# A change to a kernel

A Trainium2 kernel in raw Bass. Each change is traced through the code before it is run; then its result is given, and at the end why.

## The inputs

From the reference program:

~~~python
kernel_name = 'mk_gnn_preln_d2_gnn_r64_ec29e5'
~~~

The reference program's inputs, by name, type and shape:

~~~text
x: float32 [100000, 160]
src: int32 [25000]
dst: int32 [25000]
edge_attr_4: float32 [25000, 4]
edge_attr_8: float32 [25000, 8]
node_vec1: float32 [100000, 1]
L0_gnn_sc_w0: float32 [64, 64]
L0_gnn_sc_w1: float32 [32, 32]
L0_gnn_lin1_w0: float32 [64, 64]
L0_gnn_lin1_w1: float32 [32, 32]
L0_gnn_fc_w1: float32 [8, 64]
L0_gnn_fc_w2: float32 [64, 192]
L0_gnn_lin2_w0: float32 [96, 64]
L0_gnn_lin2_w1: float32 [96, 32]
L0_gnn_lin3_w: float32 [96, 1]
L1_gnn_W1: float32 [64, 64]
L1_gnn_W2: float32 [32, 64]
L1_gnn_W3: float32 [64, 32]
L1_gnn_W4: float32 [32, 32]
L1_gnn_W5: float32 [32, 32]
L1_gnn_Ws: float32 [64, 64]
L1_gnn_Wv: float32 [32, 32]
~~~

## The kernel

This version passes the check below. Parts that the changes do not touch are left out, as marked.

~~~python
from contextlib import ExitStack
import concourse.bass as bass
from concourse import mybir
P = 128
GD = 8
GQ = 4
D = 160
DS, DU, DV = 64, 32, 96
XW = D + 1
EW = 6
SW = 8
CW = D + 1
# ... lines 13 to 16 left out
W_WS, W_WVK, W_WV, W_WVA, W_WVB, W_END = 2211, 2275, 2371, 2403, 2499, 2595
U_C, U_A, U_D, U_B = 0, 32, 97, 193
U_SEG = 2 * P
class At:
    def __init__(self, i, c, period=4):
        self.i, self.c, self.period = i + c // period, c % period, period
    def __add__(self, n):
        return At(self.i, self.c + n, self.period)
    def __sub__(self, n):
        return At(self.i, self.c - n, self.period)
    def times(self, m, plus=0):
        return self.i * (self.period * m) + (self.c * m + plus)
    def over(self, k, m=1, plus=0):
        return self.i * (self.period // k * m) + (self.c // k * m + plus)
    def mod(self, k):
        return self.c % k
    def within(self, count):
        return not isinstance(self.i, int) or 0 <= self.i * self.period + self.c < count
def wait(eng, sem, value):
    if not (isinstance(value, int) and value <= 0):
        eng.wait_ge(sem, value)
def gnn_kernel(nc, xa, src, dst, number, edges_in, scalars_in, scalars_t_in, wpack, out):
    f32, i32 = mybir.dt.float32, mybir.dt.int32
    ALU, ACT, AX = mybir.AluOpType, mybir.ActivationFunctionType, mybir.AxisListType
    N = xa.shape[0]
    T = src.shape[1]
    Q = T // GQ
    UROWS = P * GD
    U = -(-N // UROWS)
    assert U == 2 * Q and Q % 4 == 1 and Q >= 13
# ... lines 47 to 50 left out
    dst_tab = scratch("dst_tab", (Q, P, GQ), i32)
# ... lines 52 to 62 left out
    CH = GQ * P
    dst_c = dst.rearrange("p t -> (p t)").rearrange("(b f) -> b f", f=CH)
    number_c = number.rearrange("p t -> (p t)").rearrange("(b f) -> b f", f=CH)
    row_q = row_tab.rearrange("(q c) p -> q (c p)", c=GQ)
    ed_q = edges.rearrange("p (q c) f -> q p (c f)", c=GQ)
    NU = U - 1
    x_u = xa[0:NU * UROWS, :].rearrange("(u p g) f -> u p (g f)", p=P, g=GD)
    o_u = out[0:NU * UROWS, :].rearrange("(u p g) f -> u p (g f)", p=P, g=GD)
    h_u = h1_all[0:NU * UROWS, :].rearrange("(u p g) f -> u p (g f)", p=P, g=GD)
    x_l = xa[N - UROWS:N, :].rearrange("(p g) f -> p (g f)", p=P)
    o_l = out[N - UROWS:N, :].rearrange("(p g) f -> p (g f)", p=P)
    h_l = h1_all[N - UROWS:N, :].rearrange("(p g) f -> p (g f)", p=P)
    with ExitStack() as ctx:
# ... lines 76 to 86 left out
        wp = sb("wp", [P, W_END])
# ... lines 88 to 90 left out
        t_src = sb("t_src", [P, T], i32)
# ... lines 92 to 101 left out
        minus_half = sb("minus_half", [P, GD])
        ones = sb("ones", [P, P])
        falls = sb("falls", [P, T])
        fall = sb("fall", [P, 1])
        unsorted = sb("unsorted", [P, 1], i32)
        k_dst = sb("k_dst", [P, GQ], i32)
        k_src = sb("k_src", [P, GQ], i32)
        k_num = sb("k_num", [P, GQ])
        k_ed = sb("k_ed", [P, GQ, EW])
        k_sc = sb("k_sc", [P, GQ, SW])
        k_row = sb("k_row", [P, CH], i32)
        k_rnum = sb("k_rnum", [P, CH])
        k_less = sb("k_less", [P, GQ])
        k_rank = sb("k_rank", [P, GQ])
        k_tile = sb("k_tile", [P, GQ])
        k_pos = sb("k_pos", [P, GQ])
# ... lines 118 to 124 stand in the diff
        sq1, sq2 = four("sq1", [P, GD]), two("sq2", [P, GD])
        m21, m22 = four("m21", [P, GD]), two("m22", [P, GD])
        neg1, neg2 = four("neg1", [P, GD]), two("neg2", [P, GD])
        var1, var2 = four("var1", [P, GD]), two("var2", [P, GD])
        inv1, inv2 = four("inv1", [P, GD]), two("inv2", [P, GD])
        scl1, nmr2 = four("scl1", [P, GD]), two("nmr2", [P, GD])
        hb = two("hb", [P, GD * P])
        hr = two("hr", [P, GD * 32])
        hT = two("hT", [P, 512])
        hR = two("hR", [P, P])
        x1 = two("x1", [P, GD * D])
        h1 = two("h1", [P, GD * D])
        yo = two("yo", [P, GD * D])
        i_src = two("i_src", [P, GQ], i32)
        i_dst = four("i_dst", [P, GQ], i32)
        i_put = two("i_put", [P, GQ], i32)
        q_key = two("q_key", [P, 2 * GQ])
        q_row = two("q_row", [P, GQ * P])
# ... lines 143 to 145 left out
        same = two("same", [P, GQ * P])
        carry = two("carry", [P, GQ * P])
        x_e = two("x_e", [P, GQ * XW])
# ... lines 149 to 159 left out
        x_q = [x_all[:, i * GQ * XW:(i + 1) * GQ * XW] for i in range(4)]
# ... lines 161 to 173 left out
        s_w = sem("weights_loaded")
        s_tab_in = sem("edge_tables_loaded")
# ... lines 176 to 181 left out
        s_tab_out = sem("tables_stored")
# ... lines 183 to 199 left out
        k_tab = sem("sorted_tables_loaded")
# ... lines 201 to 204 left out
        d_in = [sem(f"x_loaded{i}") for i in range(4)]
# ... lines 206 to 212 left out
        d_x1 = sem("dense_x1_ready")
        d_ln2 = sem("dense_moments2")
        d_h1 = sem("dense_h1_ready")
        d_y = sem("dense_y_ready")
        d_sth = sem2("dense_h1_stored")
        d_sto = sem2("dense_out_stored")
        e_ix = sem2("p1_index_loaded")
        e_tb = sem2("p1_tables_loaded")
        e_scl = sem("p1_scale_ready")
        e_g = sem2("p1_source_rows")
        e_ln = sem("p1_moments")
        e_relu = sem("p1_h_ready")
        e_sc = sem("p1_selectors_ready")
# ... lines 226 to 241 left out
        r_ix = [sem(f"p2_index_loaded{i}") for i in range(4)]
        r_px = sem2("p2_put_loaded")
        r_cv = [sem(f"p2_sums_loaded{i}") for i in range(4)]
        r_g = [sem(f"p2_node_rows{i}") for i in range(4)]
# ... lines 246 to 260 left out
        r_put = sem2("p2_h1_scattered")
        r_sty = sem2("p2_y_stored")
        m_ix = sem2("p3_index_loaded")
        m_px = sem2("p3_put_loaded")
        m_tb = sem2("p3_tables_loaded")
        m_y = sem2("p3_y_loaded")
        m_g = sem2("p3_h1_rows")
        m_sc = sem("p3_selectors_ready")
# ... lines 269 to 273 left out
        m_vx = sem("p3_outer_part_ready")
        m_v = sem("p3_message_ready")
        m_seg = sem("p3_sum_done")
        m_tot = sem("p3_sum_copied")
        m_o = sem("p3_out_ready")
        m_put = sem2("p3_out_scattered")
        m_z = sem("p3_first_carry_cleared")
        def x3(t, w, g):
            return t[:, :].rearrange("p (g f) -> p g f", g=g, f=w)
        def ed(par, t, a, b):
            return q_ed[par][:, t * EW + a:t * EW + b]
        def bc_mid(ap, n):
            return ap.unsqueeze(1).to_broadcast([P, n, ap.shape[1]])
        def bc_last(ap, n):
# ... lines 288 to 300 stand in the diff
            with sp.If(sp.value_load(unsorted[0:1, 0:1], min_val=0, max_val=1) > 0):
                sp.wait_ge(s_rows, 32)
                with sp.Fori(0, Q) as a:
                    sp.wait_ge(k_go, a + 1)
                    sp.dma_start(k_dst[:, :], dst.rearrange("p (q c) -> q p c", c=GQ)[a]).then_inc(k_own, 16)
                    sp.dma_start(k_src[:, :], src.rearrange("p (q c) -> q p c", c=GQ)[a]).then_inc(k_own, 16)
                    sp.dma_start(k_num[:, :], number.rearrange("p (q c) -> q p c", c=GQ)[a]).then_inc(k_own, 16)
                    sp.dma_start(k_ed[:, :, :], edges_in.rearrange("p (q c) f -> q p c f", c=GQ)[a]).then_inc(k_own, 16)
                    sp.dma_start(k_sc[:, :, :], scalars_in.rearrange("p (q c) f -> q p c f", c=GQ)[a]).then_inc(k_own, 16)
                    with sp.Fori(0, Q) as b:
                        sp.wait_ge(k_step, a * (Q * 6) + b * 6 + 1)
                        sp.dma_start(k_row[:, :], dst_c[b].partition_broadcast(P)).then_inc(k_chunk, 16)
                        sp.dma_start(k_rnum[:, :], number_c[b].partition_broadcast(P)).then_inc(k_chunk, 16)
                sp.wait_ge(k_go, Q + 1)
                sp.dma_start(t_src[:, :], src_sorted).then_inc(k_tab, 16)
                sp.dma_start(t_dst[:, :], dst_sorted).then_inc(k_tab, 16)
                sp.dma_start(t_next[0:P - 1, :], dst_sorted[1:P, :]).then_inc(k_tab, 16)
                sp.dma_start(t_next[P - 1:P, 0:T - 1], dst_sorted[0:1, 1:T]).then_inc(k_tab, 16)
                sp.dma_start(t_prev[P - 1:P, 1:T], dst_sorted[P - 1:P, 0:T - 1]).then_inc(k_tab, 16)
# ... lines 320 to 326 left out
            sp.dma_start(src_tab.rearrange("q p c -> p q c"), t_src[:, :].rearrange("p (q c) -> p q c", c=GQ)).then_inc(s_tab_out, 16)
            sp.dma_start(dst_tab.rearrange("q p c -> p q c"), t_gat[:, :].rearrange("p (q c) -> p q c", c=GQ)).then_inc(s_tab_out, 16)
# ... lines 329 to 339 left out
            def x_load(u, last=False):
                wait(sp, d_x1, u.times(4, -12))
                sp.dma_start(x_in[u.mod(4)], x_l if last else x_u[u.times(1)]).then_inc(d_in[u.mod(4)], 16)
            def dense_store(u, last=False):
                j = u.mod(2)
                if last:
                    sp.wait_ge(d_sth[1 - j], 16 * (U // 2))
                    sp.wait_ge(d_sto[1 - j], 16 * (U // 2))
                sp.wait_ge(d_h1, u.times(2, 2))
                sp.dma_start(h_l if last else h_u[u.times(1)], h1[j][:, :]).then_inc(d_sth[j], 16)
                sp.wait_ge(d_y, u.times(2, 2))
                sp.dma_start(o_l if last else o_u[u.times(1)], yo[j][:, :]).then_inc(d_sto[j], 16)
            def p1_load(q):
                j = q.mod(2)
                wait(sp, e_g[j], q.over(2, 64))
                sp.dma_start(i_src[j][:, :], src_tab[q.times(1)]).then_inc(e_ix[j], 16)
                wait(sp, n_mm, q.times(1, -1))
                sp.dma_start(q_sct[j][:, :], scalars_t[q.times(1)]).then_inc(n_in[j], 16)
            def p1_tables(q):
                j = q.mod(2)
                wait(sp, e_v, q.times(GQ, -GQ))
                sp.dma_start(q_key[j][:, :], key_tab[q.times(1)]).then_inc(e_tb[j], 16)
                sp.dma_start(q_ed[j][:, :], ed_q[q.times(1)]).then_inc(e_tb[j], 16)
                sp.dma_start(q_row[j][:, :], row_q[q.times(1)].partition_broadcast(P)).then_inc(e_tb[j], 16)
# ... lines 364 to 372 stand in the diff
                if v.mod(2) == 1 and q.within(Q):
                    p1_tables(q)
                if (v - 4).within(U):
                    dense_store(v - 4, laststore)
                if v.mod(2) == 1 and (q - 2).within(Q):
                    p1_store(q - 2)
            p1_load(At(0, 0, 2))
            for v in range(4):
                step(At(0, v))
# ... lines 382 to 394 stand in the diff
            def p2_put(q):
                j = q.mod(2)
                wait(sp, r_put[j], q.over(2, 64))
                sp.dma_start(i_put[j][:, :], put_tab[q.times(1)]).then_inc(r_px[j], 16)
            def p2_store(q):
# ... lines 400 to 406 stand in the diff
                if (v - 5).within(Q):
                    p2_put(v - 5)
                if (v - 6).within(Q):
                    p2_store(v - 6)
            for v in range(8):
                p2_step(At(0, v))
            with sp.Fori(2, Q // 4) as i:
                for c in range(4):
# ... lines 415 to 423 stand in the diff
                sp.dma_start(i_src[j][:, :], src_tab[q.times(1)]).then_inc(m_ix[j], 16)
            def p3_tables(q):
                j = q.mod(2)
                wait(sp, m_v, q.times(GQ, -GQ))
                sp.dma_start(q_key[j][:, :], key_tab[q.times(1)]).then_inc(m_tb[j], 16)
                sp.dma_start(q_ed[j][:, :], ed_q[q.times(1)]).then_inc(m_tb[j], 16)
                sp.dma_start(q_row[j][:, :], row_q[q.times(1)].partition_broadcast(P)).then_inc(m_tb[j], 16)
            def p3_y(q):
                j = q.mod(2)
                wait(sp, m_o, q.times(GQ, -GQ))
                sp.dma_start(x1[j][:, 0:GQ * D], y_tab[q.times(1)]).then_inc(m_y[j], 16)
                wait(sp, m_put[j], q.over(2, 64))
                sp.dma_start(i_put[j][:, :], put_tab[q.times(1)]).then_inc(m_px[j], 16)
# ... lines 437 to 442 stand in the diff
            p3_y(At(0, 1, 2))
            with sp.Fori(1, (Q - 1) // 2) as i:
                for c in range(2):
                    p3_load(At(i, c, 2) + 1)
                    p3_tables(At(i, c, 2))
                    p3_y(At(i, c, 2))
            p3_tables(At(0, Q - 1, 2))
            p3_y(At(0, Q - 1, 2))
            for j in range(2):
                sp.wait_ge(m_put[j], 64 * ((Q + 1 - j) // 2))
        @block.gpsimd
        def _(pool):
            nc.gpsimd.memset(t_next[:, :], N + 5).then_inc(s_fill, 1)
            nc.gpsimd.memset(t_prev[:, :], -1).then_inc(s_fill, 1)
# ... lines 457 to 463 left out
            def gather(rows, into, width, index, signal):
                pool.sem_inc(s_turn, 1)
                for t in range(GQ):
                    nc.gpsimd.indirect_dma_start(
                        into[:, t * width:(t + 1) * width], None, rows,
                        bass.IndirectOffsetOnAxis(ap=index[:, t:t + 1], axis=0)).then_inc(signal, 16)
            def scatter_tile(rows, tile, index, t, signal):
                pool.sem_inc(s_turn, 1)
                nc.gpsimd.indirect_dma_start(
                    rows, bass.IndirectOffsetOnAxis(ap=index[:, t:t + 1], axis=0), tile, None,
                    bounds_check=N - 1, oob_is_err=False).then_inc(signal, 16)
            pool.wait_ge(s_flag, 1)
            with pool.If(pool.value_load(unsorted[0:1, 0:1], min_val=0, max_val=1) > 0):
                pool.sem_inc(k_go, 1)
                with pool.Fori(0, Q) as a:
                    pool.wait_ge(k_ps, a * 7 + 7)
                    pool.sem_inc(s_turn, 1)
                    for t in range(GQ):
                        for rows, tile in ((src_sorted.rearrange("p (t o) -> (p t) o", o=1), k_src[:, t:t + 1]),
                                           (dst_sorted.rearrange("p (t o) -> (p t) o", o=1), k_dst[:, t:t + 1]),
                                           (edges.rearrange("p t f -> (p t) f"), k_ed[:, t, :]),
                                           (scalars_sorted.rearrange("p t f -> (p t) f"), k_sc[:, t, :])):
                            nc.gpsimd.indirect_dma_start(
                                rows, bass.IndirectOffsetOnAxis(ap=k_put[:, t:t + 1], axis=0), tile, None) \
# ... lines 488 to 493 stand in the diff
                wait(pool, e_relu, q.times(1, -1))
                wait(pool, e_scl, q.times(2, -2))
                gather(xa, x_e[j], XW, i_src[j], e_g[j])
            def dense_y(u):
                j = u.mod(2)
                for h in range(2):
                    pool.wait_ge(d_h1, u.times(2, h + 1))
                    if h == 0:
                        wait(pool, d_sto[j], u.over(2, 16))
                    a, b = h * GQ * D, (h + 1) * GQ * D
                    nc.gpsimd.tensor_tensor(yo[j][:, a:b], x1[j][:, a:b], h1[j][:, a:b], ALU.add).then_inc(d_y, 1)
            def inverse_root(inv, var, n, signal):
                nc.gpsimd.tensor_tensor(inv[:, 0:n], var[:, 0:n], minus_half[:, 0:n], ALU.pow).then_inc(signal, 1)
            def dense_scale(u):
                j = u.mod(4)
                pool.wait_ge(d_ln1, u.times(5, 4))
                inverse_root(inv1[j], var1[j], GD, d_scl)
                pool.wait_ge(d_scl, u.times(2, 1))
                nc.gpsimd.tensor_tensor(scl1[j][:, :], inv1[j][:, :], x3(x_in[j], XW, GD)[:, :, D], ALU.mult).then_inc(d_scl, 1)
            def dense_norm2(u):
                j = u.mod(2)
                pool.wait_ge(d_ln2, u.times(4, 4))
                inverse_root(inv2[j], var2[j], GD, d_nmr)
                pool.wait_ge(d_nmr, u.times(2, 1))
                nc.gpsimd.tensor_tensor(nmr2[j][:, :], neg2[j][:, :], inv2[j][:, :], ALU.mult).then_inc(d_nmr, 1)
            def p1_scale(q):
                j = q.mod(2)
                pool.wait_ge(e_ln, q.times(5, 4))
                inverse_root(inv_e[j], var_e[j], GQ, e_scl)
                pool.wait_ge(e_scl, q.times(2, 1))
                nc.gpsimd.tensor_tensor(scl_e[j][:, :], inv_e[j][:, :], x3(x_e[j], XW, GQ)[:, :, D], ALU.mult).then_inc(e_scl, 1)
            def step(w):
                q = At(w.i, w.c // 2, 2)
                if w.mod(2) == 1 and (q + 1).within(Q):
                    p1_gather(q + 1)
                if (w - 1).within(U):
                    dense_scale(w - 1)
                if (w - 4).within(U):
                    dense_y(w - 4)
                if (w - 3).within(U):
# ... lines 534 to 540 stand in the diff
                for c in range(4):
# ... lines 542 to 550 stand in the diff
                wait(pool, r_x1, q.times(2, -6))
                gather(xa, x_q[k], XW, i_dst[k], r_g[k])
            def p2_scatter(q):
                j = q.mod(2)
                pool.wait_ge(r_px[j], q.over(2, 16, 16))
                pool.wait_ge(r_h1, q.times(1, 1))
                for t in range(GQ):
                    scatter_tile(h1_all, h1[j][:, t * D:(t + 1) * D], i_put[j], t, r_put[j])
            def p2_step(w):
                if w.within(Q):
# ... lines 561 to 568 stand in the diff
            for w in range(Q - 1, Q + 4):
                p2_step(At(0, w))
            for j in range(2):
                pool.wait_ge(r_put[j], 64 * ((Q + 1 - j) // 2))
            pool.wait_ge(r_y, Q)
            def p3_gather(n):
                j, t = n.c // GQ % 2, n.mod(4)
                if t == 0:
                    pool.wait_ge(m_ix[j], n.over(8, 16, 16))
                wait(pool, m_ft, n.times(1, -7))
                wait(pool, m_ss, n.times(1, -7))
                pool.sem_inc(s_turn, 1)
                nc.gpsimd.indirect_dma_start(
                    h1[j][:, t * D:(t + 1) * D], None, h1_all,
                    bass.IndirectOffsetOnAxis(ap=i_src[j][:, t:t + 1], axis=0)).then_inc(m_g[j], 16)
            def p3_scatter(n):
                j, t = n.c // GQ % 2, n.mod(4)
                if t == 0:
                    pool.wait_ge(m_px[j], n.over(8, 16, 16))
# ... lines 588 to 604 left out
        def _(act):
            def dense_h1(u, h):
                j = u.mod(2)
                act.wait_ge(d_nmr, u.times(2, 2))
                wait(act, d_y, u.times(2, h - 3))
                wait(act, d_sth[j], u.over(2, 16))
# ... lines 611 to 614 left out
            def dense_relu(u, h):
                act.wait_ge(d_ln1, u.times(5, 3))
                x, hh = x_in[u.mod(4)], hb[u.mod(2)]
                for k in range(h * GQ, (h + 1) * GQ):
                    ins = nc.scalar.activation(hh[:, k * P:(k + 1) * P], x[:, k * XW + 32:k * XW + D], ACT.Relu,
# ... lines 620 to 630 left out
            def p1_relu(q):
                j = q.mod(2)
                act.wait_ge(e_ln, q.times(5, 3))
                for t in range(GQ):
                    ins = nc.scalar.activation(h_e[:, t * P:(t + 1) * P], x_e[j][:, t * XW + 32:t * XW + D], ACT.Relu,
# ... lines 636 to 646 left out
            def p1_source(n):
                act.wait_ge(e_pw, n.times(1, 1))
                j, t = n.c // GQ % 2, n.mod(4)
                act.wait_ge(e_scl, n.over(4, 2, 2))
# ... lines 651 to 653 left out
            def p1_total(n):
                act.wait_ge(e_seg, n.times(1, 1))
                j, t = n.c // GQ % 2, n.mod(4)
                if t == 0:
                    wait(act, e_st[j], n.over(8, 16))
# ... lines 659 to 674 left out
            def step(u):
                q = At(u.i, u.c // 2, 2)
                odd = u.mod(2) == 1
                if u.within(U):
                    dense_relu(u, 0)
                slot(u, 0)
                if not odd and (q + 1).within(Q):
                    net_silu(q + 1)
                if odd and (q + 1).within(Q):
                    p1_relu(q + 1)
                if u.within(U):
                    dense_copy(u, 0)
                if (u - 2).within(U):
                    dense_h1(u - 2, 0)
                if odd and (q + 1).within(Q):
                    p1_copy(q + 1)
                if u.within(U):
                    dense_relu(u, 1)
                slot(u, 1)
                if u.within(U):
                    dense_copy(u, 1)
                if (u - 2).within(U):
                    dense_h1(u - 2, 1)
# ... lines 698 to 700 left out
            for u in range(4):
                step(At(0, u))
            with act.Fori(1, U // 4) as i:
                for c in range(4):
                    step(At(i, c))
            for u in range(U - 2, U + 2):
                step(At(0, u))
            def p2_h1(q):
# ... lines 709 to 711 left out
                wait(act, r_put[j], q.over(2, 64))
# ... lines 713 to 716 left out
            def p2_relu(q):
                act.wait_ge(r_ln1, q.times(5, 3))
                for t in range(GQ):
                    ins = nc.scalar.activation(h_e[:, t * P:(t + 1) * P], x_q[q.mod(4)][:, t * XW + 32:t * XW + D],
# ... lines 721 to 757 left out
            def p3_scalars(n):
                j, t = n.c // GQ % 2, n.mod(4)
                if t == 0:
                    act.wait_ge(m_g[j], n.over(8, 64, 64))
                wait(act, m_ftr, n.times(1, -1))
                nc.scalar.activation(feat[n.mod(2)][:, 448:512], h1[j][:, t * D:t * D + DS], ACT.Copy).then_inc(m_ss, 1)
            def p3_total(n):
                j, t = n.c // GQ % 2, n.mod(4)
                act.wait_ge(m_seg, n.times(1, 1))
# ... lines 767 to 787 left out
        def _(pe):
# ... lines 789 to 792 left out
            def linear(dst_ps, main, rest, w, t):
                nc.tensor.matmul(dst_ps, main[:, t * P:(t + 1) * P], wp[:, w:w + D], start=True, stop=False)
                return nc.tensor.matmul(dst_ps[:, 0:DS], rest[:, :], wp[:, w + D + t * DS:w + D + (t + 1) * DS],
# ... lines 796 to 804 left out
            pe.wait_ge(s_w, 16)
# ... lines 806 to 811 left out
            for r, wl, kk, b, wr, cols in pieces:
                where = 32 * (r % 4)
                nc.tensor.matmul(bank[r // 4][where:where + 32, 0:cols],
                                 wp[0:kk, wl + 32 * b:wl + 32 * (b + 1)], wp[0:kk, wr:wr + cols],
# ... lines 816 to 818 left out
            def dense_mm(u, h):
                pe.wait_ge(d_hT, u.times(2, h + 1))
                for k in range(GQ):
                    if k % 2 == 0:
                        wait(pe, d_x1, u.times(4, 2 * h + k // 2 - 1))
# ... lines 824 to 835 left out
            def net_mm(q):
                pe.wait_ge(n_in[q.mod(2)], q.over(2, 16, 16))
                wait(pe, e_fte, q.times(GQ, -GQ))
                for h in range(2):
                    ins = nc.tensor.matmul(bank[4][:, h * P:(h + 1) * P],
                                           wp[0:32, W_FC1 + h * P:W_FC1 + (h + 1) * P], q_sct[q.mod(2)][:, :],
# ... lines 842 to 851 left out
            def p1_parts(n):
# ... lines 853 to 855 left out
                nc.tensor.matmul(bank[7][:, U_C:U_C + 97], f[:, 0:P], wp[:, W_R1:W_R1 + 97], start=True, stop=True)
                nc.tensor.matmul(bank[7][:, U_D:U_D + 161], f[:, P:2 * P], wp[:, W_R2:W_R2 + 161],
                                 start=True, stop=False)
                nc.tensor.matmul(bank[7][:, U_B:U_B + 65], f[:, 2 * P:3 * P], wp[:, W_R3:W_R3 + 65],
                                 start=False, stop=True).then_inc(e_u, 1)
            def p1_source(n):
                j, t = n.c // GQ % 2, n.mod(4)
                if t == 0:
                    pe.wait_ge(e_hT, n.over(4, 1, 1))
                    pe.wait_ge(n_act, n.over(4, 1, 1))
# ... lines 866 to 868 left out
                nc.tensor.matmul(b[:, D:D + 192], q_hid[j][:, t // 2 * P:(t // 2 + 1) * P],
                                 wp[:, W_FC2 + t % 2 * 192:W_FC2 + (t % 2 + 1) * 192],
                                 start=True, stop=True).then_inc(e_pw, 1)
            def p1_sum(n, dense_copied):
                j, t = n.c // GQ % 2, n.mod(4)
                if t == 0:
                    pe.wait_ge(e_sc, n.over(4, 1, 1))
# ... lines 876 to 879 left out
                nc.tensor.matmul(bank[1][:, U_SEG:U_SEG + CW], same[j][:, t * P:(t + 1) * P], v_e[n.mod(2)][:, :],
                                 start=True, stop=False)
                nc.tensor.matmul(bank[1][:, U_SEG:U_SEG + CW], carry[j][:, t * P:(t + 1) * P], before,
                                 start=False, stop=True).then_inc(e_seg, 1)
            def p1_feat_t(n, q1):
                pe.wait_ge(e_ft, n.times(1, 1))
                wait(pe, e_fte, n.times(1))
                if n.mod(4) == 2 and (n + 2).within(T):
                    pe.wait_ge(e_hT, (n + 2).over(4, 1, 1))
# ... lines 889 to 894 left out
            def slot(u, h):
                s = At(u.i, 2 * u.c + h, 8)
                q1 = At(u.i, u.c // 2, 2) + 1
                if (u - 1).within(U):
# ... lines 899 to 907 left out
                if (s - 3).within(T):
                    p1_sum(s - 3, u.times(2, h) if u.within(U) else 2 * U)
            def step(u):
                q = At(u.i, u.c // 2, 2)
                odd = u.mod(2) == 1
                slot(u, 0)
                if not odd and (q + 1).within(Q):
                    net_mm(q + 1)
                if u.within(U):
                    dense_tr(u, 0)
                slot(u, 1)
                if u.within(U):
                    dense_tr(u, 1)
# ... lines 921 to 923 left out
            for u in range(4):
                step(At(0, u))
            with pe.Fori(1, U // 4) as i:
                for c in range(4):
                    step(At(i, c))
            for u in range(U - 2, U + 2):
                step(At(0, u))
# ... lines 931 to 941 left out
            pe.wait_ge(d_x1, 4 * U)
# ... lines 943 to 967 left out
            def p3_sum(n):
                j, t = n.c // GQ % 2, n.mod(4)
                if t == 0:
                    pe.wait_ge(m_sc, n.over(4, 1, 1))
# ... lines 972 to 975 left out
                nc.tensor.matmul(b[:, 0:D], same[j][:, t * P:(t + 1) * P], v_e[n.mod(2)][:, 0:D], start=True, stop=False)
                nc.tensor.matmul(b[:, 0:D], carry[j][:, t * P:(t + 1) * P], before, start=False, stop=True).then_inc(m_seg, 1)
# ... lines 978 to 992 left out
        def _(v):
            V = nc.vector
            def moment_part(part, st, su, df, sq, m2, neg, var, n, signal):
# ... lines 996 to 1004 left out
                ins.then_inc(signal, 1)
            def rest_of(into, rows, neg, n, signal):
                V.tensor_tensor(x3(into, 32, n), x3(rows, XW, n)[:, :, 0:32], bc_last(neg[:, 0:n], 32), ALU.add) \
                    .then_inc(signal, 1)
            v.wait_ge(s_tab_in, 80)
# ... lines 1010 to 1015 left out
            with v.If(v.value_load(unsorted[0:1, 0:1], min_val=0, max_val=1) > 0):
                V.memset(k_tile[:, :], 0.0).then_inc(k_step, 1)
                with v.Fori(0, Q) as a:
                    v.wait_ge(k_own, a * 80 + 80)
                    V.memset(k_rank[:, :], 0.0).then_inc(k_z, 1)
                    with v.Fori(0, Q) as b:
# ... lines 1022 to 1026 left out
                        counted(V.tensor_tensor(k_cmp, bc_mid(k_row[:, :], GQ), bc_last(k_dst[:, :], CH), ALU.subtract), 1)
                        counted(V.tensor_scalar(k_cmp, k_cmp, -1.0, 1.0, ALU.max, ALU.min), 2)
                        counted(V.scalar_tensor_tensor(k_cmp, k_cmp, float(FAR), bc_mid(k_rnum[:, :], GQ),
                                                       ALU.mult, ALU.add), 3)
                        counted(V.tensor_tensor(k_cmp, k_cmp, bc_last(k_num[:, :], CH), ALU.is_lt), 4)
                        counted(V.tensor_reduce(k_less[:, :], k_cmp, AX.X, ALU.add), 5)
# ... lines 1033 to 1043 left out
                v.wait_ge(k_tab, 80)
# ... lines 1045 to 1050 left out
            V.tensor_tensor(f_put[:, :], f_dst[:, :], f_next[:, :], ALU.is_equal).then_inc(s_tabc, 1)
# ... lines 1052 to 1061 left out
            v.wait_ge(s_w, 16)
# ... lines 1063 to 1069 left out
            def piece(r, cols, into, at, factor):
                w = 32 * (r % 4)
                return V.tensor_scalar(into[w:w + 32, at:at + cols], bank[r // 4][w:w + 32, 0:cols], factor, None, ALU.mult)
# ... lines 1073 to 1090 left out
            for w in (W_SC, W_L1):
                V.tensor_scalar(wp[:, w:w + DS], wp[:, w:w + DS], LS, None, ALU.mult)
                V.tensor_scalar(wp[:, w + DS:w + D], wp[:, w + DS:w + D], LV, None, ALU.mult)
                V.tensor_scalar(wp[:, w + D:w + D + 4 * DS], wp[:, w + D:w + D + 4 * DS], LS, None, ALU.mult)
            V.tensor_scalar(wp[:, W_FC2:W_FC2 + 384], wp[:, W_FC2:W_FC2 + 384], DS ** -0.5, None, ALU.mult)
            FS = 0.25 * float(DV) ** -0.5
            V.tensor_scalar(wp[:, W_R1:W_R1 + 32], wp[:, W_R1:W_R1 + 32], FS, None, ALU.mult)
            V.tensor_scalar(wp[:, W_R1 + 32:W_R1 + 33], wp[:, W_R1 + 32:W_R1 + 33], 0.1 * FS, None, ALU.mult)
            V.tensor_scalar(wp[:, W_R1 + 33:W_R1 + 97], wp[:, W_R1 + 33:W_R1 + 97], FS, None, ALU.mult)
            V.tensor_scalar(wp[:, W_R2:W_R2 + 96], wp[:, W_R2:W_R2 + 96], FS, None, ALU.mult)
            for w in (W_R2 + 96, W_R3):
                V.tensor_scalar(wp[:, w:w + 1], wp[:, w:w + 1], 0.1 * FS * I3, None, ALU.mult)
                V.tensor_scalar(wp[:, w + 1:w + 65], wp[:, w + 1:w + 65], FS * I3, None, ALU.mult)
# ... lines 1104 to 1107 left out
            def dense_stats(u):
                j = u.mod(4)
                v.wait_ge(d_in[j], u.over(4, 16, 16))
                for k in range(GD):
                    ins = V.bn_stats(st1[j][:, k, :], x_in[j][:, k * XW:k * XW + D])
                ins.then_inc(d_ln1, 1)
            def dense_moments(u, part):
                j = u.mod(4)
                v.wait_ge(d_ln1, u.times(5, part))
                moment_part(part, st1[j], su1[j], df1[j], sq1[j], m21[j], neg1[j], var1[j], GD, d_ln1)
            def dense_rest(u):
                rest_of(hr[u.mod(2)], x_in[u.mod(4)], neg1[u.mod(4)], GD, d_ln1)
            def dense_x1(u, pair):
# ... lines 1121 to 1123 left out
                if pair % 2 == 0:
                    wait(v, d_y, u.times(2, h - 3))
                v.wait_ge(d_mm, u.times(4, pair + 1))
                for k in (2 * pair, 2 * pair + 1):
                    ins = V.scalar_tensor_tensor(x1[j][:, k * D:(k + 1) * D], bank[2 + pair % 2][:, k % 2 * D:(k % 2 + 1) * D],
                                                 scl1[u.mod(4)][:, k:k + 1], x_in[u.mod(4)][:, k * XW:k * XW + D],
                                                 ALU.mult, ALU.add)
                ins.then_inc(d_x1, 1)
            def dense_stats2(u, pair):
                j = u.mod(2)
                v.wait_ge(d_x1, u.times(4, pair + 1))
                for k in (2 * pair, 2 * pair + 1):
                    ins = V.bn_stats(st2[j][:, k, :], x1[j][:, k * D:(k + 1) * D])
                if pair == 3:
                    ins.then_inc(d_ln2, 1)
            def dense_moments2(u, part):
# ... lines 1140 to 1151 stand in the diff
                for t in range(GQ):
                    ins = V.bn_stats(st_e[j][:, t, :], x_e[j][:, t * XW:t * XW + D])
                ins.then_inc(e_ln, 1)
            def p1_moments(q, part):
                j = q.mod(2)
                v.wait_ge(e_ln, q.times(5, part))
                moment_part(part, st_e[j], su_e[j], df_e[j], sq_e[j], m2_e[j], neg_e[j], var_e[j], GQ, e_ln)
            def p1_rest_rows(q):
# ... lines 1160 to 1166 stand in the diff
                V.tensor_tensor(xr[n.mod(2)][:, 65:161].rearrange("p (u i) -> p u i", i=3), bc_last(bank[7][:, U_C:U_C + DU], 3),
                                bc_mid(ed(j, t, 1, 4), DU), ALU.mult).then_inc(e_vx, 1)
            def p1_message(n):
                j, t = n.c // GQ % 2, n.mod(4)
                v.wait_ge(e_vx, n.times(1, 1))
                wait(v, e_seg, n.times(1, -1))
                V.scalar_tensor_tensor(v_e[n.mod(2)][:, :], bank[7][:, U_A:U_A + CW], ed(j, t, 0, 1), xr[n.mod(2)][:, :],
                                       ALU.mult, ALU.add).then_inc(e_v, 1)
            def p1_features(n, part):
                j, t = n.c // GQ % 2, n.mod(4)
                g, w, f = g_e[n.mod(2)], bank[5 + n.mod(2)][:, D:D + 192], feat[n.mod(2)]
                if part == 0:
                    if t == 0:
                        v.wait_ge(e_sc, n.over(4, 1, 1))
# ... lines 1181 to 1194 left out
            def step(u):
                s0, s1 = At(u.i, 2 * u.c, 8), At(u.i, 2 * u.c + 1, 8)
                q1 = At(u.i, u.c // 2, 2) + 1
                now, ahead, tile = (u - 1).within(U), (u + 1).within(U), s0.within(T)
                rows = u.mod(2) == 0 and q1.within(Q)
# ... lines 1200 to 1229 left out
                if rows:
# ... lines 1231 to 1239 left out
                if rows:
# ... lines 1241 to 1247 left out
                if rows:
# ... lines 1249 to 1253 left out
                if rows:
# ... lines 1255 to 1267 left out
            for u in range(4):
                step(At(0, u))
            with v.Fori(1, U // 4) as i:
                for c in range(4):
                    step(At(i, c))
            for u in range(U - 2, U + 2):
                step(At(0, u))
# ... lines 1275 to 1280 left out
            def p2_stats(q):
                v.wait_ge(r_g[q.mod(4)], q.over(4, 64, 64))
                for t in range(GQ):
                    ins = V.bn_stats(st_e[q.mod(2)][:, t, :], x_q[q.mod(4)][:, t * XW:t * XW + D])
# ... lines 1285 to 1289 left out
            def p2_angle(q, part):
# ... lines 1291 to 1293 left out
                if part == 0:
                    v.wait_ge(r_cv[q.mod(4)], q.over(4, 16, 16))
                    ins = V.tensor_tensor(ang[:, 0:GQ], x3(cv[q.mod(4)], CW, GQ)[:, :, 0], x3(x_q[q.mod(4)], XW, GQ)[:, :, D],
# ... lines 1297 to 1314 left out
            def p2_scales(q, part):
                j = q.mod(2)
                sines, half2, scales = trig[4][j], trig[5][j], trig[6][j]
                attr = x3(x_q[q.mod(4)], XW, GQ)[:, :, D]
# ... lines 1319 to 1332 left out
            def p2_self(q):
# ... lines 1334 to 1336 left out
                for t in range(GQ):
                    ins = V.scalar_tensor_tensor(part2[j][:, t * D:(t + 1) * D],
                                                 bank[2 + 2 * j + t // 2][:, t % 2 * D:(t % 2 + 1) * D],
                                                 trig[6][j][:, t:t + 1], x_q[q.mod(4)][:, t * XW:t * XW + D], ALU.mult, ALU.add)
# ... lines 1341 to 1369 left out
            def p2_y(q):
                j = q.mod(2)
                v.wait_ge(r_h1, q.times(1, 1))
                wait(v, r_sty[j], q.over(2, 16))
                V.tensor_tensor(yo[j][:, 0:GQ * D], x1[j][:, 0:GQ * D], h1[j][:, 0:GQ * D], ALU.add).then_inc(r_y, 1)
            def p2_step(q):
# ... lines 1376 to 1402 left out
                if c:
                    p2_norm2(q - 2, 0)
                if a:
                    p2_angle(q, 5)
                if c:
                    p2_norm2(q - 2, 1)
                if b:
                    p2_x1(q - 1)
                if a:
                    p2_angle(q, 6)
                if b:
                    p2_stats2(q - 1)
                if a:
                    p2_angle(q, 7)
# ... lines 1417 to 1431 stand in the diff
            v.wait_ge(m_z, 1)
# ... lines 1433 to 1440 stand in the diff
                V.tensor_scalar(f[:, 0:D], h, ed(j, t, 0, 1), None, ALU.mult)
                turned = bass.AP(tensor=q_ed[j], offset=t * EW + 1, ap=[[GQ * EW, P], [1, 3], [0, DU], [1, 3]])
                V.tensor_tensor(f[:, D:D + 3 * DV].rearrange("p (s u i) -> p s u i", s=3, i=3),
                                h[:, DS:D].rearrange("p (u i) -> p u i", i=3).unsqueeze(1).to_broadcast([P, 3, DU, 3]),
                                turned, ALU.mult).then_inc(m_ft, 1)
            def p3_message(n):
                j, t = n.c // GQ % 2, n.mod(4)
                b = bank[2 + n.mod(2)]
                v.wait_ge(m_u, n.times(1, 1))
                x = xr[n.mod(2)]
                V.tensor_tensor(x[:, DS:D].rearrange("p (u i) -> p u i", i=3), bc_last(b[:, D:D + DU], 3),
                                bc_mid(ed(j, t, 1, 4), DU), ALU.mult).then_inc(m_vx, 1)
            def p3_message_sum(n):
                v.wait_ge(m_vx, n.times(1, 1))
                wait(v, m_seg, n.times(1, -1))
                V.tensor_tensor(v_e[n.mod(2)][:, 0:D], bank[2 + n.mod(2)][:, 0:D], xr[n.mod(2)][:, 0:D], ALU.add) \
                    .then_inc(m_v, 1)
            def p3_out(n):
                j, t = n.c // GQ % 2, n.mod(4)
                if t == 0:
                    v.wait_ge(m_y[j], n.over(8, 16, 16))
                    wait(v, m_put[j], n.over(8, 64))
# ... lines 1463 to 1468 stand in the diff
                if (n - 2).within(T):
                    p3_message(n - 2)
                if (n - 4).within(T):
# ... lines 1472 to 1478 stand in the diff
                    p3_slot(At(i, c, 8))
            for n in range(T - GQ, T + 4):
                p3_slot(At(0, n, 8))
def pack_weights(np, w):
    pack = np.zeros((P, W_END), np.float32)
    u3 = np.arange(DU) * 3
    def kron(a, shift=0):
        k = np.zeros((DV, DV), np.float32)
        for i in range(3):
            k[np.ix_(u3 + i, u3 + (i + shift) % 3)] = a
        return k
    for col, w0, w1 in ((W_SC, "L0_gnn_sc_w0", "L0_gnn_sc_w1"), (W_L1, "L0_gnn_lin1_w0", "L0_gnn_lin1_w1")):
        pack[0:32, col:col + DS] = w[w0][32:64]
# ... lines 1492 to 1517 left out
def kernel(**inputs):
# ... lines 1519 to 1522 left out
    N, E = w["x"].shape[0], w["src"].shape[0]
    T = -(-E // (P * GQ)) * GQ
# ... lines 1525 to 1528 left out
    y, rows = w["edge_attr_4"], by_tile(w["edge_attr_8"], 0)
    arrays = {
        "xa": np.ascontiguousarray(np.concatenate([w["x"], w["node_vec1"]], 1)),
# ... lines 1532 to 1535 left out
        "scalars_in": rows,
        "scalars_t_in": np.ascontiguousarray(rows.reshape(P, T // GQ, GQ * SW).transpose(1, 2, 0)),
        "wpack": pack_weights(np, w),
# ... lines 1539 to 1546 left out
~~~

## The check

Each version is built for the chip and then run in the instruction-level simulator with its race detector on. The run must end, and the outputs must be finite and agree with the reference within bounds. A version can fail by a data race, a semaphore race, a deadlock, NaN or inf, wrong values, a read of memory that it has not written, or a refusal by the build. The simulator fills memory that was never written with NaN and refuses most reads of bytes that still belong to an earlier tile. The race detector takes semaphore waits and drains, with what follows from them, as order. Queue order serves between TensorE's matmuls and transposes, except in the row-tile case below; on another engine it does not order a compute instruction's write after an earlier compute instruction's read, whatever the distance. It also counts as data races, when nothing orders them, two engines on one PSUM bank and 32-partition quadrant, reads included; two matmuls from different row tiles of one tiling mode into one bank and quadrant; and two Pool instructions in which different Q7 cores both read or both write the same 16 partitions, the cores being counted from each operand's start partition. A wait on an engine's compute instruction covers its earlier compute instructions. Most reads of SBUF or PSUM bytes last written under another tensor's name are refused, padding included.

## Change 1, to the kernel above

~~~diff
--- before.py
+++ after.py
@@ -118,7 +118,7 @@
         k_put = sb("k_put", [P, GQ], i32)
         x_all = sb("x_all", [P, 4 * GD * XW])
         x_in = [x_all[:, i * GD * XW:(i + 1) * GD * XW] for i in range(4)]
-        k_cmp = x_all[:, 0:GQ * CH].rearrange("p (c f) -> p c f", c=GQ)
+        k_cmp = x_all[:, 2 * GD * XW:2 * GD * XW + GQ * CH].rearrange("p (c f) -> p c f", c=GQ)
         st1, st2 = four("st1", [P, GD, 6]), two("st2", [P, GD, 6])
         su1, su2 = four("su1", [P, GD, 2]), two("su2", [P, GD, 2])
         df1, df2 = four("df1", [P, GD]), two("df2", [P, GD])
@@ -288,13 +288,15 @@
             return ap.unsqueeze(2).to_broadcast([P, ap.shape[1], n])
         @block.sync
         def _(sp):
-            sp.dma_start(wp[:, :], wpack).then_inc(s_w, 16)
             sp.dma_start(t_src[:, :], src).then_inc(s_tab_in, 16)
             sp.dma_start(t_dst[:, :], dst).then_inc(s_tab_in, 16)
+            sp.dma_start(wp[:, :], wpack).then_inc(s_w, 16)
             sp.wait_ge(s_fill, 2)
             sp.dma_start(t_next[0:P - 1, :], dst[1:P, :]).then_inc(s_tab_in, 16)
             sp.dma_start(t_next[P - 1:P, 0:T - 1], dst[0:1, 1:T]).then_inc(s_tab_in, 16)
             sp.dma_start(t_prev[P - 1:P, 1:T], dst[P - 1:P, 0:T - 1]).then_inc(s_tab_in, 16)
+            for u in range(2):
+                sp.dma_start(x_in[u], x_u[u]).then_inc(d_in[u], 16)
             sp.dma_start(edges.rearrange("p t f -> p (t f)"), edges_in.rearrange("p t f -> p (t f)")).then_inc(s_rows, 16)
             sp.dma_start(scalars_t.rearrange("q f p -> (q f) p"), scalars_t_in.rearrange("q f p -> (q f) p")).then_inc(s_rows, 16)
             sp.wait_ge(s_flag, 1)
@@ -364,9 +366,12 @@
             def p1_store(q):
                 sp.wait_ge(e_tot, q.times(GQ, GQ))
                 sp.dma_start(sum_tab[q.times(1)], tot[q.mod(2)][:, :]).then_inc(e_st[q.mod(2)], 16)
+            def p2_index(q):
+                wait(sp, r_g[q.mod(4)], q.over(4, 64))
+                sp.dma_start(i_dst[q.mod(4)][:, :], dst_tab[q.times(1)]).then_inc(r_ix[q.mod(4)], 16)
             def step(v, last=False, laststore=False):
                 q = At(v.i, v.c // 2, 2)
-                if v.within(U):
+                if v.within(U) and (v - 2).within(U):
                     x_load(v, last)
                 if v.mod(2) == 0 and (q + 1).within(Q):
                     p1_load(q + 1)
@@ -382,13 +387,13 @@
             with sp.Fori(1, U // 4) as i:
                 for c in range(4):
                     step(At(i, c))
-            for v in range(U - 2, U + 4):
-                step(At(0, v), last=v == U - 1, laststore=v == U + 3)
+            for v in range(U - 2, U + 3):
+                step(At(0, v), last=v == U - 1)
+            for q in range(4):
+                p2_index(At(0, q))
+            step(At(0, U + 3), laststore=True)
             for j in range(2):
                 sp.wait_ge(e_st[j], 16 * ((Q + 1 - j) // 2))
-            def p2_index(q):
-                wait(sp, r_g[q.mod(4)], q.over(4, 64))
-                sp.dma_start(i_dst[q.mod(4)][:, :], dst_tab[q.times(1)]).then_inc(r_ix[q.mod(4)], 16)
             def p2_sums(q):
                 wait(sp, r_x1, q.times(2, -6))
                 sp.dma_start(cv[q.mod(4)], sum_tab[q.times(1)]).then_inc(r_cv[q.mod(4)], 16)
@@ -400,7 +405,7 @@
                 sp.wait_ge(r_y, q.times(1, 1))
                 sp.dma_start(y_tab[q.times(1)], yo[q.mod(2)][:, 0:GQ * D]).then_inc(r_sty[q.mod(2)], 16)
             def p2_step(v):
-                if v.within(Q):
+                if v.within(Q) and not At(v.i, v.c).within(4) or not isinstance(v.i, int):
                     p2_index(v)
                 if (v - 1).within(Q):
                     p2_sums(v - 1)
@@ -415,9 +420,6 @@
                     p2_step(At(i, c))
             for v in range(Q - 1, Q + 6):
                 p2_step(At(0, v))
-            for j in range(2):
-                sp.wait_ge(r_sty[j], 16 * ((Q + 1 - j) // 2))
-                sp.wait_ge(r_put[j], 64 * ((Q + 1 - j) // 2))
             def p3_load(q):
                 j = q.mod(2)
                 wait(sp, m_g[j], q.over(2, 64))
@@ -437,6 +439,9 @@
             p3_load(At(0, 0, 2))
             p3_load(At(0, 1, 2))
             p3_tables(At(0, 0, 2))
+            for j in range(2):
+                sp.wait_ge(r_sty[j], 16 * ((Q + 1 - j) // 2))
+                sp.wait_ge(r_put[j], 64 * ((Q + 1 - j) // 2))
             p3_y(At(0, 0, 2))
             p3_load(At(0, 2, 2))
             p3_tables(At(0, 1, 2))
@@ -488,6 +493,7 @@
                                 .then_inc(k_sct, 16)
                     pool.wait_ge(k_sct, a * 256 + 256)
                     pool.sem_inc(k_go, 1)
+                pool.wait_ge(k_tab, 80)
             def p1_gather(q):
                 j = q.mod(2)
                 pool.wait_ge(e_ix[j], q.over(2, 16, 16))
@@ -534,7 +540,8 @@
                     dense_norm2(w - 3)
                 if w.mod(2) == 0 and q.within(Q):
                     p1_scale(q)
-            p1_gather(At(0, 0, 2))
+            pool.wait_ge(s_tab_in, 80)
+            gather(xa, x_e[0], XW, t_src, e_g[0])
             for w in range(4):
                 step(At(0, w))
             with pool.Fori(1, U // 4) as i:
@@ -542,9 +549,6 @@
                     step(At(i, c))
             for w in range(U - 2, U + 4):
                 step(At(0, w))
-            for j in range(2):
-                pool.wait_ge(d_sth[j], 16 * (U // 2))
-                pool.wait_ge(d_sto[j], 16 * (U // 2))
             def p2_gather(q):
                 k = q.mod(4)
                 pool.wait_ge(r_ix[k], q.over(4, 16, 16))
@@ -561,8 +565,12 @@
                     p2_gather(w)
                 if (w - 4).within(Q):
                     p2_scatter(w - 4)
+            pool.wait_ge(d_x1, 4 * U)
             for w in range(4):
                 p2_step(At(0, w))
+            for j in range(2):
+                pool.wait_ge(d_sth[j], 16 * (U // 2))
+                pool.wait_ge(d_sto[j], 16 * (U // 2))
             with pool.Fori(1, Q // 4) as i:
                 for c in range(4):
                     p2_step(At(i, c))
@@ -1140,12 +1148,9 @@
                 j = u.mod(2)
                 v.wait_ge(d_ln2, u.times(4, part))
                 moment_part(part, st2[j], su2[j], df2[j], sq2[j], m22[j], neg2[j], var2[j], GD, d_ln2)
-            def selectors(j, loaded, value, signal):
-                v.wait_ge(loaded, value)
-                rows = x3(q_row[j], P, GQ)
-                V.tensor_tensor(x3(same[j], P, GQ), rows, bc_last(q_key[j][:, 0:GQ], P), ALU.is_equal)
-                ins = V.tensor_tensor(x3(carry[j], P, GQ), rows, bc_last(q_key[j][:, GQ:2 * GQ], P), ALU.is_equal)
-                ins.then_inc(signal, 1)
+            def selector(into, j, key):
+                return V.tensor_tensor(x3(into[j], P, GQ), x3(q_row[j], P, GQ),
+                                       bc_last(q_key[j][:, key * GQ:(key + 1) * GQ], P), ALU.is_equal)
             def p1_stats(q):
                 j = q.mod(2)
                 v.wait_ge(e_g[j], q.over(2, 64, 64))
@@ -1160,7 +1165,9 @@
                 rest_of(hr_e[q.mod(2)], x_e[q.mod(2)], neg_e[q.mod(2)], GQ, e_ln)
             def p1_selectors(q):
                 wait(v, e_seg, q.times(GQ, -GQ))
-                selectors(q.mod(2), e_tb[q.mod(2)], q.over(2, 48, 48), e_sc)
+                v.wait_ge(e_tb[q.mod(2)], q.over(2, 48, 48))
+                selector(same, q.mod(2), 0)
+                selector(carry, q.mod(2), 1).then_inc(e_sc, 1)
             def p1_outer(n):
                 j, t = n.c // GQ % 2, n.mod(4)
                 v.wait_ge(e_xb, n.times(1, 1))
@@ -1417,15 +1424,18 @@
                 if b:
                     for part in (1, 2, 3):
                         p2_moments2(q - 1, part)
+            v.wait_ge(d_y, 2 * U)
             for q in range(4):
+                if q == 2:
+                    for j in range(2):
+                        v.wait_ge(d_sth[j], 16 * (U // 2))
+                        v.wait_ge(d_sto[j], 16 * (U // 2))
                 p2_step(At(0, q))
             with v.Fori(1, Q // 4) as i:
                 for c in range(4):
                     p2_step(At(i, c))
             for q in range(Q - 1, Q + 3):
                 p2_step(At(0, q))
-            for j in range(2):
-                v.wait_ge(r_sty[j], 16 * ((Q + 1 - j) // 2))
             V.memset(xr[0][:, 0:DS], 0.0)
             V.memset(xr[1][:, 0:DS], 0.0)
             V.memset(tot[1][:, :], 0.0).then_inc(m_z, 1)
@@ -1433,8 +1443,6 @@
             def p3_features(n):
                 j, t = n.c // 4 % 2, n.mod(4)
                 if t == 0:
-                    wait(v, m_seg, n.times(1, -GQ))
-                    selectors(j, m_tb[j], n.over(8, 48, 48), m_sc)
                     v.wait_ge(m_g[j], n.over(8, 64, 64))
                 wait(v, m_ftr, n.times(1, -1))
                 f, h = feat[n.mod(2)], h1[j][:, t * D:(t + 1) * D]
@@ -1463,6 +1471,11 @@
                 v.wait_ge(m_tot, n.times(1, 1))
                 V.scalar_tensor_tensor(yo[j][:, t * D:(t + 1) * D], tot[j][:, t * CW:t * CW + D], 0.0,
                                        x1[j][:, t * D:(t + 1) * D], ALU.max, ALU.add).then_inc(m_o, 1)
+            def p3_same(n):
+                j = n.c // GQ % 2
+                wait(v, m_seg, n.times(1, -GQ))
+                v.wait_ge(m_tb[j], n.over(8, 48, 48))
+                selector(same, j, 0)
             def p3_slot(n):
                 if n.within(T):
                     p3_features(n)
@@ -1472,7 +1485,15 @@
                     p3_out(n - 4)
                 if (n - 2).within(T):
                     p3_message_sum(n - 2)
+                if n.mod(4) == 3 and (n + 1).within(T):
+                    p3_same(n + 1)
+                if n.mod(4) == 0 and n.within(T):
+                    selector(carry, n.c // GQ % 2, 1).then_inc(m_sc, 1)
+            p3_same(At(0, 0, 8))
             for n in range(8):
+                if n == GQ:
+                    for j in range(2):
+                        v.wait_ge(r_sty[j], 16 * ((Q + 1 - j) // 2))
                 p3_slot(At(0, n, 8))
             with v.Fori(1, (Q - 1) // 2) as i:
                 for c in range(8):
~~~

### Trace

1. Inventory in diff order.
   - `k_cmp` moves to column `2 * GD * XW` of `x_all`.
   - On sync, the `wp` load goes third, and `x_in[0]` and `x_in[1]` load early on `d_in[0]` and `d_in[1]`.
   - `p2_index` is defined earlier. `step` skips `x_load` for 0 and 1. Four `p2_index` calls precede `step(At(0, U + 3))`, and `p2_step` skips them.
   - The sync waits on `r_sty` and `r_put` move behind `p3_load(0)`, `p3_load(1)` and `p3_tables(0)`.
   - Pool waits `k_tab` 80 inside its If. The first gather uses `t_src` and waits `s_tab_in` 80 in place of `e_ix[0]`.
   - Pool's waits on `d_sth` and `d_sto` move behind four `p2_step`s, and `d_x1` 4U is waited first.
   - Vector: `selectors` is split into `selector` calls. Waits `d_y`, `d_sth` and `d_sto` are added in phase 2. The `r_sty` wait moves to n == 4. `p3_same` and the carry selector get new places.

2. `k_cmp` bounds: 2 * 8 * 161 = 2576, plus 4 * 512 = 2048, ends at 4624. `x_all` has 4 * 1288 = 5152 columns. `x_in[0]` and `x_in[1]` fill 0 to 2575. The early loads and the sort scratch are therefore disjoint. `x_in[2]` is loaded only after sync's If, which holds `sp.wait_ge(k_go, Q + 1)`. Disjointness and that wait settle it as far as printed lines go.

3. Early x loads: each `d_in[u]` gets one 16 for trip 0, the value `dense_stats` waits for (`u.over(4, 16, 16)` = 16). In `step`, v = 2 gives (v - 2).within true, so `x_load(2)` runs. In the Fori, `within` is true for a register. v = U - 2 and U - 1 also load. Every u is loaded exactly once.

4. First gather, index data: `t_src` column t for t = 0..3 equals `src_tab[0]`, which is stored with "p (q c)". All five `s_tab_in` DMAs make 80. On an unsorted input the table is rewritten by sync, and five `k_tab` increments make 80, waited by `pool.wait_ge(k_tab, 80)`. The values and the read order are right.

5. What went with `p1_gather(At(0, 0, 2))`? Its first line was `pool.wait_ge(e_ix[j], q.over(2, 16, 16))`, i.e. `e_ix[0]` ≥ 16. Sync still runs `p1_load(At(0, 0, 2))`, which writes `i_src[0]` by DMA with `e_ix[0]` += 16. No gather reads that copy now. The next writer of `i_src[0]` is `p1_load(2)`, in sync's step v = 2 (q = 1, q + 1 = 2). Does its guard still cover the first DMA?

6. The guard is `wait(sp, e_g[j], q.over(2, 64))` = `e_g[0]` ≥ 64. Those 64 come from the four gathers of step 4. Pool issued them after `s_tab_in` 80 and perhaps `k_tab` 80, and `e_ix[0]` ≥ 16 follows from neither. Before the change, the gather waited for `e_ix[0]`, so 64 on `e_g[0]` implied that the first load had landed. Now it does not.

7. Does another sync wait in between close it? `p1_load(0)`: the `n_mm` wait value is -1, skipped. `p1_load(1)`: `e_g[1]` value 0 and `n_mm` 0, skipped. `p1_tables(0)` at v = 1: `e_v` -4, skipped. `x_load(2)`: `d_x1` 8 - 12, skipped. `dense_store` starts at v = 4. In `p1_load(2)` the wait `n_mm` ≥ 1 stands after the `i_src` DMA. Pool's gather of q = 1 waits `e_ix[1]`, but sync waits for nothing behind that gather before `p1_load(2)` writes `i_src[0]`.

8. Does the shared queue order the two writes? The Trainium skill's DMA page says that two DMAs through the same engine or queue are not ordered in their writes, and that the completion semaphore is what an author has. The kernel acts on that elsewhere: `dense_store` with `last` waits `d_sth[1 - j]` before an overlapping store from the same queue. So `i_src[0]` has two unordered DMA writes. The gather of q = 2 waits `e_ix[0]` ≥ 32, which needs both, so no semaphore race arises there; but either write may land last. Later trips (q = 4: `e_g[0]` ≥ 128, behind `e_ix[0]` ≥ 32) are ordered again. Finding: a write-write race, once per run, on both sorted and unsorted inputs.

9. Phase 2 entry: `x_q` covers columns 0 to 2575, old `x_in[0]` and `x_in[1]`. `pool.wait_ge(d_x1, 4 * U)` covers Vector's reads, and ScalarE's `dense_relu` feeds the matmuls behind `d_x1`. `p2_scatter(0)` first runs at w = 4, after the moved `d_sth` waits. Vector's `p2_x1(0)` at q = 1 writes `x1[0]`, which only Pool's `dense_y` and the earlier dense readers used; `d_y` 2U covers them. `p2_norm2(0)` is at q = 2, behind the `d_sth` and `d_sto` waits, so `h1` and `yo` are overwritten late enough, as far as the shortened `p2_h1` shows.

10. `p2_index`: q = 0..3 are issued once before the last dense step. `p2_step` skips v = 0..3, issues 4..7, loops with a register, and finishes at Q - 1. `r_ix` counts stay 16 per use.

11. Phase 3 selectors: `p3_same(0)` comes before slot 0. Slot 3 builds tile group 1, slot 7 group 2 with `m_seg` ≥ 4, while messages up to 5 are already issued, so no cycle. Carry follows at slots 0, 4, 8 and signals `m_sc`, which PE waits at t == 0. `p3_tables(q)` waits `m_v` ≥ 4q - 4, later on Vector than both selectors of q - 2. `p3_out(0)` writes `yo` at slot 4, after the `r_sty` wait. `p3_y(0)` overwrites `x1[0]` and `i_put[0]` after the sync waits. Whether phase 2 uses `q_row` or `q_ed` lies in lines left out.

12. Weighing: the phase moves hold on the printed lines. The lost `e_ix[0]` wait leaves the two DMAs into `i_src[0]` with no order on any schedule. It is met near the start, before any wrong value would be compared. The remaining doubt is whether the detector grants order between two DMAs of one queue. The forecast is a data race on `i_src[0]`.

Verdict before the run: it fails with a data race (chance of passing: 30 in 100).

### Result

The version failed with a data race.

~~~text
RaceCondition: Single-core race (core 0)
WRITE(i_src0) without proper synchronization with prior op WRITE(i_src0) that updates p1_index_loaded0 to 16, but this WRITE only waited on p1_index_loaded0 >= 0. Both are SDMA packets (numbered per (queue, engine) ring, over the whole run, in the order their producers registered them): prior is packets on HWDGE queue of SP (qSPDynamicHW) engines 0,1,2,3,4,5,6,7,8,9,10,11,12,13,14,15 (#16 on engine 0); current is packets on HWDGE queue of SP (qSPDynamicHW) engines 0,1,2,3,4,5,6,7,8,9,10,11,12,13,14,15 (#24 on engine 0): same ring (engine 0), but no packet from #16 up to (not including) #24 car [cut]
Prior Instruction I-188 :  SP DMACopy wait:S[tables_stored]>=96 out=[dt.int32@i_src0_set:[[4, 128], [1, 4]]] in=[dt.int32@src_tab_set:[[4, 128], [1, 4]]] queue=qSPDynamicHW mode=Copy oob_is_err=True cce_op=AluOpType.bypass single_packet=False ant_dge_precooked=True  update:S[p1_index_loaded0]+=16
Current Instruction I-197 :  SP DMACopy wait:S[p1_source_rows0]>=64 out=[dt.int32@i_src0_set:[[4, 128], [1, 4]]] in=[dt.int32@src_tab_set+1024:[[4, 128], [1, 4]]] queue=qSPDynamicHW mode=Copy oob_is_err=True cce_op=AluOpType.bypass single_packet=False ant_dge_precooked=True  update:S[p1_index_loaded0]+=16
~~~

## Trying a fix

Steps 5 to 8 found this fault. The prior write I-188 is `p1_load(0)`, adding 16 to `p1_index_loaded0`; the current write I-197 is `p1_load(2)`, waiting only for `p1_source_rows0` 64. A repair must make sync wait for `e_ix[j]` before rewriting `i_src[j]`; Pool's early gather can stay.

~~~diff
--- before.py
+++ after.py
@@ -354,4 +354,5 @@
             def p1_load(q):
                 j = q.mod(2)
+                wait(sp, e_ix[j], q.over(2, 16))
                 wait(sp, e_g[j], q.over(2, 64))
                 sp.dma_start(i_src[j][:, :], src_tab[q.times(1)]).then_inc(e_ix[j], 16)
~~~

For q = 2 the new wait asks `e_ix[0]` for 16, exactly the first load's increment, so both writes are ordered. For q = 0 and 1 the value is 0 and is skipped; later values count only loads already issued by sync, so no deadlock arises, and further increments are issued after the wait. The remaining risk is a second race at the moved phase waits, resting on left-out lines; the printed ones appear ordered. Chance of passing: 82 in 100.

The patched version passed the check.

The run confirms that sync's wait on `e_ix[j]` removes the race, in the simulator; the patched version was not run on a chip. The patch cures the fault and keeps the early gather. The wait adds order only at q = 2: the value is 0 for q = 0 and 1, and from q = 3 on the `e_g[j]` wait already implies it. The first load of `i_src[0]`, which no gather reads, also stays. The try said that a repair must make sync wait for `e_ix[j]`, which is too strict: a wait of Pool on `e_ix[0]` for 16 before its first gather would order the two writes as well, through `e_g[0]`, but would hold that gather back again. The printed lines show no other place to mend.

## Why change 1 failed

The deciding rule is on the Trainium skill's DMA page: two DMAs through one engine or queue are not ordered in their writes; the full completion count is the order. Before the change, Pool's first gather waited for that count, and sync's wait on the gathers passed it on. On a chip the result could be wrong: if the first load landed last, the gather of q = 2 would read the indices of q = 0.

The trace in hindsight. The forecast of a data race was right, and steps 5 to 8 decided it. The result settles step 12's doubt, "whether the detector grants order between two DMAs of one queue": it granted none to this pair of writes, on one ring. The patched version, with one added wait in `p1_load`, settles the doubts of steps 9 and 11 for the simulator only. Step 9 leaned on left-out lines of `p2_h1`, and step 11 left the phase 2 use of `q_row` and `q_ed` open.

To carry over. When a consumer is pointed at another copy of its data, but the load of the old buffer stays, check that the next DMA into that buffer still waits, directly or through a chain, for the old load's full completion count; the shared queue does not order the two writes.
